# A change to a kernel

A Trainium2 kernel in raw Bass. Each change is traced through the code before it is run; then its result is given, and at the end why.

## The inputs

From the reference program:

~~~python
kernel_name = 'mk_decoder_preln_d4_seqx_r8_5f64c3'
~~~

The reference program's inputs, by name, type and shape:

~~~text
x: float32 [4, 512, 128]
ctx_1024: float32 [4, 77, 128]
mask_BxS2_bk1: bool [4, 77]
L0_attn_W_qkv: float32 [128, 2048]
L0_attn_W_z: float32 [128, 1024]
L0_attn_W_b: float32 [128, 16]
L0_attn_W_a: float32 [128, 16]
L0_attn_dt_bias: float32 [16]
L0_attn_A_log: float32 [16]
L0_attn_conv_w: float32 [2048, 4]
L0_attn_norm_w: float32 [64]
L0_attn_W_out: float32 [1024, 128]
L0_xattn_Wq: float32 [128, 128]
L0_xattn_bq: float32 [128]
L0_xattn_Wk: float32 [128, 128]
L0_xattn_bk: float32 [128]
L0_xattn_Wv: float32 [128, 128]
L0_xattn_bv: float32 [128]
L0_xattn_Wo: float32 [128, 128]
L0_xattn_bo: float32 [128]
L0_ffn_gate_w: float32 [16, 128]
L0_ffn_gate_bias: float32 [16]
L0_ffn_w1: float32 [16, 64, 128]
L0_ffn_w2: float32 [16, 128, 64]
L0_ffn_w3: float32 [16, 64, 128]
L0_ffn_ws1: float32 [64, 128]
L0_ffn_ws2: float32 [128, 64]
L0_ffn_ws3: float32 [64, 128]
L1_attn_c_attn_w: float32 [384, 128]
L1_attn_c_attn_b: float32 [384]
L1_attn_q2l_w: float32 [32, 8]
L1_attn_q2l_b: float32 [32]
L1_attn_kv2l_w: float32 [32, 8]
L1_attn_kv2l_b: float32 [32]
L1_attn_l2o_w: float32 [8, 32]
L1_attn_l2o_b: float32 [8]
L1_attn_wqk_w: float32 [32, 32]
L1_attn_wqk_b: float32 [32]
L1_attn_cproj_w: float32 [128, 128]
L1_attn_cproj_b: float32 [128]
L1_xattn_Wq: float32 [128, 128]
L1_xattn_bq: float32 [128]
L1_xattn_Wk: float32 [128, 128]
L1_xattn_bk: float32 [128]
L1_xattn_Wv: float32 [128, 128]
L1_xattn_bv: float32 [128]
L1_xattn_Wo: float32 [128, 128]
L1_xattn_bo: float32 [128]
L1_ffn_router_DE: float32 [128, 8]
L1_ffn_w1_eDF: float32 [8, 128, 352]
L1_ffn_w3_eDF: float32 [8, 128, 352]
L1_ffn_w2_eFD: float32 [8, 352, 128]
L1_ffn_ws1_DF: float32 [128, 352]
L1_ffn_ws3_DF: float32 [128, 352]
L1_ffn_ws2_FD: float32 [352, 128]
L2_attn_Wk: float32 [128, 128]
L2_attn_Wq: float32 [128, 128]
L2_attn_Wv: float32 [128, 128]
L2_attn_Wo: float32 [128, 128]
L2_attn_bo: float32 [128]
L2_attn_kln_g: float32 [8]
L2_attn_kln_b: float32 [8]
L2_attn_qln_g: float32 [8]
L2_attn_qln_b: float32 [8]
L2_xattn_Wq: float32 [128, 1024]
L2_xattn_Wkv: float32 [128, 2048]
L2_xattn_Wo: float32 [1024, 128]
L2_xattn_bo: float32 [128]
L2_ffn_Wq: float32 [128, 512]
L2_ffn_Wk: float32 [128, 512]
L2_ffn_Wv: float32 [128, 512]
L2_ffn_Wqa: float32 [128, 64]
L2_ffn_Wqb: float32 [64, 512]
L2_ffn_Wka: float32 [128, 64]
L2_ffn_Wkb: float32 [64, 512]
L2_ffn_Wg1a: float32 [128, 16]
L2_ffn_Wg1b: float32 [16, 512]
L2_ffn_bg1: float32 [512]
L2_ffn_Wg2a: float32 [128, 16]
L2_ffn_Wg2b: float32 [16, 512]
L2_ffn_bg2: float32 [512]
L2_ffn_We: float32 [128, 4]
L2_ffn_Wga: float32 [128, 64]
L2_ffn_Wgb: float32 [64, 512]
L2_ffn_norm_w: float32 [64]
L2_ffn_Wo: float32 [512, 128]
L3_attn_W_in: float32 [512, 128]
L3_attn_conv_w: float32 [256, 1, 4]
L3_attn_conv_b: float32 [256]
L3_attn_W_ssm: float32 [258, 256]
L3_attn_A_log: float32 [2]
L3_attn_D_skip: float32 [2]
L3_attn_dt_bias: float32 [2]
L3_attn_W_out: float32 [128, 256]
L3_xattn_weight: float32 [128, 128]
L3_xattn_kp_w: float32 [128, 128]
L3_xattn_kp_b: float32 [128]
L3_ffn_ln_w: float32 [128]
L3_ffn_ln_b: float32 [128]
L3_ffn_router_w: float32 [128, 8]
L3_ffn_gate_w: float32 [8, 128, 256]
L3_ffn_up_w: float32 [8, 128, 256]
L3_ffn_down_w: float32 [8, 256, 128]
L3_ffn_sh_gate: float32 [128, 256]
L3_ffn_sh_up: float32 [128, 256]
L3_ffn_sh_down: float32 [256, 128]
~~~

## The kernel

This version passes the check below. Parts that the changes do not touch are left out, as marked.

~~~python
from contextlib import ExitStack
import numpy as np
import concourse.bass as bass
from concourse import mybir
F32 = mybir.dt.float32
I32 = mybir.dt.int32
BF16 = mybir.dt.bfloat16
U8 = mybir.dt.uint8
ALU = mybir.AluOpType
ACT = mybir.ActivationFunctionType
AX = mybir.AxisListType.X
P = 128
B, T, D = 4, 512, 128
NT = T // P
S2 = 77
OUT = 7
STAGES = list(range(12))
class Core:
# ... lines 19 to 32 left out
        self.psum = ctx.enter_context(nc.psum_tensor("psum", [P, 8, 512], F32))
    def sb(self, name, shape, dt=F32):
        return self.ctx.enter_context(self.nc.sbuf_tensor(name, shape, dt))
    def pass_sem(self, name):
        s = self.ctx.enter_context(self.nc.semaphore(name))
        self.pass_sems.append(s.num)
        return s
    def sem(self, name):
        s = self.half.enter_context(self.nc.semaphore(name))
        self.half_sems.append(s.num)
# ... lines 43 to 54 left out
    def bank(self, n):
        return self.psum[:, n, :]
    def warm(self, pe, count, bank=OUT):
        for _ in range(count):
            pe.matmul(self.bank(bank), self.ident_bf[:, :], self.ident_bf[:, :].unsqueeze(1).to_broadcast([P, NT, P]),
                      start=True, stop=True)
    def project(self, pe, features, weight, first=True, last=True):
        for t in range(NT):
            ins = pe.matmul(self.psum[:, OUT, t * P:(t + 1) * P], features[:, t * P:(t + 1) * P], weight,
                            start=first and t == 0, stop=last, skip_group_check=True)
        return ins
class Chain:
    def __init__(self, engine, sem, count=0):
        self.engine, self.sem, self.count = engine, sem, count
# ... lines 69 to 72 left out
def newton_rsqrt(dve, chain, v, y, t):
    chain.link(dve.tensor_scalar(y.bitcast(I32), v.bitcast(I32), 1, None, ALU.arith_shift_right))
    chain.link(dve.tensor_scalar(y.bitcast(I32), y.bitcast(I32), -1, 0x5F3759DF, ALU.mult, ALU.add))
    for last in (False, False, True):
        chain.link(dve.scalar_tensor_tensor(out=t, in0=y, scalar=-0.5, in1=y, op0=ALU.mult, op1=ALU.mult))
        chain.link(dve.tensor_tensor(t, t, v, ALU.mult))
        chain.link(dve.scalar_tensor_tensor(out=t if last else y, in0=t, scalar=0.5 if last else 1.5, in1=y,
                                            op0=ALU.add, op1=ALU.mult))
    chain.link(dve.tensor_tensor(y, y, t, ALU.add))
class Norm:
# ... lines 83 to 106 left out
    def block(self, add, bias=None, keep=False, norm=True, turn=True, scale=None, shift=None, src=None, eps=1e-5):
        m, nc, u, h, k = self.m, self.m.nc, self.uses, self.turns, self.keeps
        src = m.x if src is None else src
        with nc.Block(no_gpsimd_drain=True) as block:
            @block.scalar
            def _(act):
                for half in range(2 if turn else 0):
                    act.wait_ge(self.xn_turned, 2 * h + half + 1)
                    act.activation(m.xnT[:, half * 2 * P:(half + 1) * 2 * P], m.psum[:, half, 0:2 * P], ACT.Identity,
                                   scale=1.0 if scale is None else scale,
                                   bias=0.0 if shift is None else shift)
            @block.tensor
            def _(pe):
                if norm:
                    m.warm(pe, 9, 2)
                    pe.wait_ge(self.chain, self.links + bool(add) + 9)
                    m.warm(pe, 6, 2)
                for half in range(2 if turn else 0):
                    for t in range(2):
                        pe.wait_ge(self.xn_ready, NT * u + 2 * half + t + 1)
                        ins = pe.transpose(m.psum[:, half, t * P:(t + 1) * P], m.xn[:, 2 * half + t, :], m.ident)
# ... lines 128 to 154 left out
        self.turns += bool(turn)
        self.keeps += bool(keep)
        self.biases += bias is not None
def rank_experts(dve, chain, score, cmp, cmp2, lower, rank, E):
# ... lines 159 to 161 left out
    chain.link(dve.tensor_tensor(cmp, of_j, of_e, ALU.is_ge))
# ... lines 163 to 166 left out
def experts_stage(m, name, w, E, inter, route, weigh_output):
# ... lines 168 to 176 left out
    first = {g: min(n for n, t in enumerate(tiles) if t[0] == g) for g in range(groups)}
    last = {g: max(n for n, t in enumerate(tiles) if t[0] == g) for g in range(groups)}
    N = len(tiles)
    with ExitStack() as ctx:
# ... lines 181 to 202 left out
        with nc.Block(no_gpsimd_drain=True) as block:
            @block.tensor
            def _(pe):
# ... lines 206 to 209 left out
                def spread(g):
                    if g == 0:
                        if weigh_output:
                            m.warm(pe, 18, 4)
                        pe.wait_ge(gate_ready, 1)
                        for t in range(NT):
                            ins = pe.transpose(m.psum[0:E, 6, t * P:(t + 1) * P], gate[:, t, :], m.ident)
                        ins.then_inc(gate_turned, 1)
                        pe.wait_ge(gateT_ready, 1)
                    if g >= 2:
                        if weigh_output:
                            pe.wait_ge(hidden_ready, first[g - 2] + 1)
# ... lines 222 to 240 left out
                for n in range(N + 1):
                    if n < N:
# ... lines 243 to 246 left out
                        elif n == first[0]:
                            spread(0)
                            spread(1)
                        elif g is not None and n == first[g] and g + 1 < groups:
# ... lines 251 to 255 left out
            def _(act):
# ... lines 257 to 265 left out
                for n in range(N):
                    if n == first[0]:
                        act.wait_ge(gate_turned, 1)
                        act.activation(gateT[:, :], m.psum[0:E, 6, :], ACT.Copy).then_inc(gateT_ready, 1)
                    silu_of(n)
            @block.vector
            def _(dve):
# ... lines 273 to 276 left out
                def weigh_input(g):
                    dve.wait_ge(spread_ready, g + 1)
                    if g >= 2:
                        dve.wait_ge(up_ready, last[g - 2] + 1)
                    dve.tensor_tensor(gated[:, g % 2, :], m.xnT[:, :], m.bank(4 + g % 2),
                                      ALU.mult).then_inc(gated_ready, 1)
                for n in range(N):
                    g, _, r = tiles[n]
                    if not weigh_output:
                        if n == first[0]:
                            weigh_input(0)
                            weigh_input(1)
                        elif g is not None and n == first[g] and g + 1 < groups:
# ... lines 290 to 302 left out
def route_grouped(m, lower16, lower4, bias):
    E, G = 16, 4
    def route(dve, chain, logits, work, cmp, gate, gate_ready):
# ... lines 306 to 308 left out
        chain.link(dve.tensor_reduce(group[:, :, 0:G], biased.rearrange("p t (g e) -> p t g e", g=G), AX, ALU.max))
        rank_experts(dve, chain, group[:, :, 0:G], cmp[:, 0, :, 0:G, 0:G], cmp[:, 1, :, 0:G, 0:G],
                     lower4, rank[:, :, 0:G], G)
        chain.link(dve.tensor_scalar(keep[:, :, 0:G], rank[:, :, 0:G], 2.0, None, ALU.is_lt))
        kept = keep[:, :, 0:G].unsqueeze(3).to_broadcast([P, NT, G, E // G])
        grouped = lambda a: a.rearrange("p t (g e) -> p t g e", g=G)
        chain.link(dve.tensor_tensor(grouped(biased), grouped(biased), kept, ALU.mult))
        chain.link(dve.tensor_scalar(group[:, :, 0:G], keep[:, :, 0:G], 1e30, -1e30, ALU.mult, ALU.add))
        chain.link(dve.tensor_tensor(grouped(biased), grouped(biased),
                                     group[:, :, 0:G].unsqueeze(3).to_broadcast([P, NT, G, E // G]), ALU.add))
# ... lines 319 to 322 left out
def route_top1(m, lower):
    E = 8
# ... lines 325 to 331 left out
H = 16
HD = D // H
def cross_attention_stage(m, name, w):
    nc = m.nc
    cut = [(0, 6), (6, 12), (12, 16)]
    with ExitStack() as ctx:
# ... lines 338 to 343 left out
        prob = sb("prob", [P, NT, H, S2])
# ... lines 345 to 347 left out
        mixed = sb("mixed", [P, T])
# ... lines 349 to 352 left out
        scores_ready = sem("scores")
# ... lines 354 to 360 left out
        mixed_ready = sem("mixed")
        chain_sem = sem("chain")
        with nc.Block(no_gpsimd_drain=True) as block:
            @block.tensor
            def _(pe):
# ... lines 366 to 371 left out
                for t in range(NT):
                    base = 3 * (t % 2)
                    if t >= 2:
                        pe.wait_ge(shifted, t - 1)
                    for n, (a, b) in enumerate(cut):
                        ins = pe.matmul(m.psum[:, base + n, 0:(b - a) * S2], qT[:, t * P:(t + 1) * P],
                                        k_heads[:, a:b, :].rearrange("p h s -> p (h s)"),
                                        start=True, stop=True)
                    ins.then_inc(scores_ready, 1)
                for t in range(NT):
                    pe.wait_ge(exps_ready, t + 1)
                    m.warm(pe, 6)
                    pe.wait_ge(probs_ready, t + 1)
                    m.warm(pe, 4)
                for h in range(H + 2):
                    if h < H:
                        if h >= 2:
                            pe.wait_ge(copied_dve if h % 2 == 0 else copied_act, h // 2)
                        for t in range(NT):
                            ins = pe.transpose(m.psum[0:S2, h % 2, t * P:(t + 1) * P],
                                               prob[:, t, h, :], m.ident)
# ... lines 393 to 399 left out
                pe.wait_ge(mixed_ready, 1)
                m.project(pe, mixed[:, :], w["wo"])
            @block.scalar
            def _(act):
# ... lines 404 to 406 left out
                for t in range(NT):
                    act.wait_ge(shifted, t + 1)
                    act.activation(prob[:, t, :, :], prob[:, t, :, :], ACT.Exp,
                                   scale=float(HD) ** -0.5).then_inc(exps_ready, 1)
                for h in range(1, H, 2):
# ... lines 412 to 414 left out
                    act.activation(turned[:, h % 3, :], m.psum[0:S2, h % 2, :], ACT.Copy).then_inc(copied_act, 1)
                act.wait_ge(mixed_psum, H)
                act.activation(mixed[:, :], m.bank(6), ACT.Copy).then_inc(mixed_ready, 1)
            @block.vector
            def _(dve):
                chain = Chain(dve, chain_sem)
                def normalise_tile(dve, chain, t):
                    dve.wait_ge(exps_ready, t + 1)
                    chain.link(dve.tensor_reduce(total[:, t, :], prob[:, t, :, :], AX, ALU.add))
                    chain.link(dve.reciprocal(total[:, t, :], total[:, t, :]))
                    dve.tensor_tensor(prob[:, t, :, :], prob[:, t, :, :],
# ... lines 426 to 433 left out
                        v[:, r:H:4, 8 * r:8 * r + 8],
                        m.psum[0:S2, 2, 0:D].rearrange("p (q r d) -> p q r d", r=4, d=HD)[:, :, r, :],
                        w["bv"].rearrange("p (q r d) -> p q r d", r=4, d=HD)[:, :, r, :], ALU.add)
                ins.then_inc(k_heads_ready, 1)
                for t in range(NT):
                    dve.wait_ge(scores_ready, t + 1)
                    base = 3 * (t % 2)
                    part = lambda n: m.psum[:, base + n, 0:(cut[n][1] - cut[n][0]) * S2].rearrange(
                        "p (h s) -> p h s", s=S2)
                    for n, (a, b) in enumerate(cut):
                        ins = dve.tensor_reduce(peak[:, t, a:b], part(n), AX, ALU.max)
                    chain.link(ins)
                    for n, (a, b) in enumerate(cut):
                        ins = dve.tensor_tensor(prob[:, t, a:b, :], part(n),
                                                peak[:, t, a:b].unsqueeze(2).to_broadcast([P, b - a, S2]),
                                                ALU.subtract)
                    ins.then_inc(shifted, 1)
                    if t >= 1:
                        normalise_tile(dve, chain, t - 1)
                normalise_tile(dve, chain, NT - 1)
                for h in range(0, H, 2):
                    dve.wait_ge(head_turned, h + 1)
                    if h >= 3:
                        dve.wait_ge(mixed_psum, h - 2)
                    dve.tensor_copy(turned[:, h % 3, :], m.psum[0:S2, h % 2, :]).then_inc(copied_dve, 1)
def stage_l0_xattn(m):
    cross_attention_stage(m, "l0_xattn", m.weights("l0_xattn"))
def stage_l1_xattn(m):
    cross_attention_stage(m, "l1_xattn", m.weights("l1_xattn"))
def causal_attention(m, name, q_of, k_of, head_of, v, ones_of, shared, mixed):
    nc = m.nc
    G, R, W, SLOTS = 4, 4, 32, 3
# ... lines 466 to 476 stand in the diff
        peak = sb("peak", [P, G, NT, R])
        coarse = sb("coarse", [P, 2, NT, R], BF16)
        shift = sb("shift", [P, 2, NT, R, W])
        shiftT = sb("shiftT", [P, G, T], BF16)
        prob = sb("prob", [P, SLOTS, R, T])
        inverse = sb("inverse", [P, T])
        one_bf = sb("one_bf", [P, P], BF16)
        cleared = sem("cleared")
        scores_ready = sem("scores")
        peak_ready = sem("peak")
        coarse_ready = sem("coarse")
        shift_ready = sem("shift")
        shift_psum = sem("shift_psum")
        shiftT_ready = sem("shiftT")
        shifted_psum = sem("shifted")
        exps_ready = sem("exps")
        causal = sem("causal")
# ... lines 494 to 514 stand in the diff
                                      k_of(g)[quad(r), 0:(i + 1) * P], start=True, stop=False)
                        for r in range(R):
                            ins = pe.matmul(m.psum[:, base + r, i * P:(i + 1) * P], m.ident_bf[:, :], m.later_bf[:, :],
# ... lines 518 to 560 stand in the diff
            def _(act):
                for n, (kind, g, i) in enumerate(steps):
# ... lines 563 to 594 stand in the diff
                        dve.tensor_copy(coarse[:, g % 2, :, :], peak[:, g, :, :]).then_inc(coarse_ready, 1)
                        dve.wait_ge(coarse_ready, g + 1)
                        if g == 0:
                            dve.wait_ge(cleared, 1)
                        dve.tensor_copy(shift[:, g % 2, :, :, 0], coarse[:, g % 2, :, :])
# ... lines 600 to 606 stand in the diff
                    dve.wait_ge(inverse_ready, 1 if shared else g + 1)
                    dve.tensor_tensor(mixed[:, 0 if shared else g, :], m.bank(mix_bank(g)), inverse[:, :],
                                      ALU.mult).then_inc(mixed_ready, 1)
def stage_l1_attn(m):
    nc, w = m.nc, m.weights("l1_attn")
    G, name = 4, "l1_attn"
    with ExitStack() as ctx:
        sb = lambda n, shape, dt=F32: ctx.enter_context(nc.sbuf_tensor(f"{name}_{n}", shape, dt))
        sem = lambda n: m.sem(f"{name}_{n}")
        q = sb("q", [P, G, T])
        k = sb("k", [P, G, T])
        v = sb("v", [P, NT, H, 32])
        mixed = sb("mixed", [P, G, T])
        pre = ExitStack()
        psb = lambda n, shape, dt=F32: pre.enter_context(nc.sbuf_tensor(f"{name}_{n}", shape, dt))
        qkv = psb("qkv", [P, 3, T])
        latent = psb("latent", [P, 2, T])
        turned = psb("rotated", [P, 2, T])
        qkv_psum = sem("qkv_psum")
        qkv_ready = sem("qkv_ready")
        lat_psum = sem("lat_psum")
        lat_ready = sem("lat_ready")
        rot_psum = sem("rot_psum")
        rot_ready = sem("rot_ready")
        wqk_psum = sem("wqk_psum")
        wqk_read = sem("wqk_read")
        v_psum = sem("v_psum")
        v_read = sem("v_read")
        chain_sem = sem("pre_chain")
        with nc.Block(no_gpsimd_drain=True) as block:
            @block.tensor
            def _(pe):
                for n in range(3):
                    pe.matmul(m.bank(n), w["qkv"][:, n, :], m.xnT[:, :], start=True,
                              stop=True).then_inc(qkv_psum, 1)
                for n in range(2 * G + 2):
                    if n < 2 * G:
                        pe.wait_ge(qkv_ready, n // G + 1)
                        if n >= 2:
                            pe.wait_ge(lat_ready, n - 1)
                        pe.matmul(m.bank(3 + n % 2), w["q2l" if n < G else "kv2l"][:, n % G, :],
                                  qkv[:, n // G, :], start=True, stop=True).then_inc(lat_psum, 1)
                    if 1 <= n <= 2 * G:
# ... lines 650 to 654 left out
                    if 2 <= n < G + 2:
# ... lines 656 to 668 left out
            def _(act):
# ... lines 670 to 673 left out
                for n in range(2 * G):
# ... lines 675 to 677 left out
                    act.activation(latent[:, n % 2, :], m.bank(3 + n % 2), ACT.Identity,
                                   bias=w["q2l_b" if n < G else "kv2l_b"]).then_inc(lat_ready, 1)
            @block.vector
            def _(dve):
                chain = Chain(dve, chain_sem)
                for n in range(2 * G + 1):
                    if n < 2 * G:
                        dve.wait_ge(lat_ready, n + 1)
                        dve.wait_ge(rot_psum, n + 1)
                        if 2 <= n < G:
                            dve.wait_ge(wqk_psum, n - 1)
                        out = turned[:, n % 2, :] if n < G else k[:, n - G, :]
                        chain.link(dve.tensor_tensor(out, m.bank(5), m.const["sin"], ALU.mult))
                        if n >= G:
                            tmp = mixed[:, n - G, :]
# ... lines 693 to 696 left out
                    if 1 <= n <= G:
# ... lines 698 to 707 left out
        causal_attention(m, name, lambda g: q[:, g, :], lambda g: k[:, g, :], lambda g, r: 4 * g + r, v,
                         lambda g: m.const["ones"][:, 0:32], False, mixed)
        y_psum = sem("y_psum")
        y_ready = sem("y_ready")
        with nc.Block(no_gpsimd_drain=True) as block:
            @block.tensor
            def _(pe):
                for g in range(G):
                    ins = pe.matmul(m.bank(6), w["l2o"][:, g, :], mixed[:, g, :], start=g == 0, stop=g == G - 1)
# ... lines 717 to 723 left out
def stage_l2_attn(m):
    nc, w, name = m.nc, m.weights("l2_attn"), "l2_attn"
    with ExitStack() as ctx:
# ... lines 727 to 731 left out
        mixed = sb("mixed", [P, 1, T])
# ... lines 733 to 746 left out
        with nc.Block(no_gpsimd_drain=True) as block:
            @block.tensor
            def _(pe):
# ... lines 750 to 754 left out
                for link in (4, 6, 11):
                    pe.wait_ge(chain_sem, link)
                    m.warm(pe, 7, 5)
                pe.wait_ge(chain_sem, 17)
                m.warm(pe, 4, 5)
                pe.wait_ge(c_ready, 1)
                for n in range(2):
                    for t in range(NT):
                        ins = pe.transpose(m.psum[:, 3 + n, t * P:(t + 1) * P], c[:, n, t, :], m.ident)
# ... lines 764 to 773 left out
            def _(dve):
                chain = Chain(dve, chain_sem)
                chain.link(dve.memset(v[:, :, :, :], 0.0))
                for n, column in enumerate((w["k_g"], w["k_b"])):
# ... lines 778 to 805 left out
        causal_attention(m, name, lambda g: q[:, :], lambda g: k[:, g, :], lambda g, r: 4 * r + g, v,
                         lambda g: w["ones_of"][:, g, :], True, mixed)
        with nc.Block(no_gpsimd_drain=True) as block:
            @block.tensor
            def _(pe):
                m.project(pe, mixed[:, 0, :], w["wo"])
def stage_l2_xattn(m):
    nc, w, name = m.nc, m.weights("l2_xattn"), "l2_xattn"
    W, J = 64, 8
    limit = 5.0 * W ** 0.5
    with ExitStack() as ctx:
# ... lines 817 to 822 left out
        prob = sb("prob", [S2, 3, T])
        rec = sb("reciprocal", [P, 2, T])
        mixed = sb("mixed", [P, 2, T])
# ... lines 826 to 831 left out
        prob_ready = sem("prob")
        pair_psum = sem("pair")
        mixed_ready = sem("mixed")
        out_done = sem("out")
        chain_sem = sem("chain")
        with nc.Block(no_gpsimd_drain=True) as block:
            @block.tensor
            def _(pe):
# ... lines 840 to 856 left out
                def mix(h):
                    j, half = divmod(h, 2)
                    pe.wait_ge(prob_ready, h + 1)
                    if half == 0 and j >= 2:
                        pe.wait_ge(mixed_ready, j - 1)
                    a = 2 * (j % 2)
                    pe.matmul(m.bank(a), v[:, j, half, :], prob[:, h % 3, :], start=half == 0, stop=half == 1)
                    pe.matmul(m.bank(a + 1), m.const["halves"][0:S2, half, :], prob[:, h % 3, :],
                              start=half == 0, stop=half == 1).then_inc(pair_psum, 1)
                def project(j):
                    pe.wait_ge(mixed_ready, j + 1)
                    m.project(pe, mixed[:, j % 2, :], w["wo"][:, j, :], j == 0, j == J - 1).then_inc(out_done, 1)
# ... lines 869 to 880 left out
            def _(act):
                def query(j):
# ... lines 883 to 885 left out
                    act.activation(q[:, j % 2, :], m.bank(4), ACT.Copy).then_inc(q_ready, 1)
                query(0)
                for h in range(H):
# ... lines 889 to 893 left out
                    act.activation(prob[:, h % 3, :], clipped[:, h % 2, :], ACT.Exp,
                                   scale=W ** -0.5).then_inc(prob_ready, 1)
            @block.vector
            def _(dve):
                chain = Chain(dve, chain_sem)
                def quotient(dve, chain, j):
                    a = 2 * (j % 2)
                    dve.wait_ge(pair_psum, 2 * j + 2)
                    chain.link(dve.reciprocal(rec[:, j % 2, :], m.bank(a + 1)))
                    if j >= 2:
                        dve.wait_ge(out_done, j - 1)
                    dve.tensor_tensor(mixed[:, j % 2, :], m.bank(a), rec[:, j % 2, :],
                                      ALU.mult).then_inc(mixed_ready, 1)
                chain.link(dve.memset(v[:, :, :, :], 0.0))
                dve.wait_ge(kv_psum, 1)
                for half in range(2):
                    rows = m.const["halves_rows"][:, half:half + 1]
                    for n, (a, b) in enumerate(((0, 6), (6, 8))):
# ... lines 912 to 939 left out
def stage_l3_attn(m):
    nc, w, name = m.nc, m.weights("l3_attn"), "l3_attn"
    NH, NS = 2, 64
    with ExitStack() as ctx:
# ... lines 944 to 976 left out
        mixed = sem("mixed")
        y_ready = sem("y")
        chain_sem, act_chain = sem("chain"), sem("act_chain")
        last = lambda i: T - i * P
        with nc.Block(no_gpsimd_drain=True) as block:
            @block.tensor
            def _(pe):
# ... lines 984 to 986 left out
                m.warm(pe, 14)
                pe.wait_ge(xs_ready, NH)
                for n, cols in ((4, w["w_b"]), (5, w["w_c"])):
                    for c in range(NH):
                        pe.matmul(m.bank(n), cols[:, c, :], xs[:, c, :], start=c == 0, stop=c == NH - 1)
# ... lines 992 to 996 left out
                for c in range(NH):
                    for t in range(NT):
                        ins = pe.transpose(m.psum[:, c, t * P:(t + 1) * P], xs[:, c, t * P:(t + 1) * P], m.ident)
                    ins.then_inc(x_turned, 1)
                m.warm(pe, 10)
                pe.wait_ge(dt_logged, 1)
                m.warm(pe, 12)
# ... lines 1004 to 1006 left out
                for n in range(2 * NT + 1):
                    if n < 2 * NT:
                        h, i = divmod(n, NT)
# ... lines 1010 to 1012 left out
                        for k in range(i, NT):
                            pe.matmul(m.psum[:, bank, (k - i) * P:last(i)],
                                      m.const["after"] if k == i else m.const["ones"],
                                      a_from[:, h, k, 0:last(k)], start=k == i, stop=k == NT - 1)
                        rows = slice(NS * h, NS * h + NS)
                        pe.matmul(m.psum[:, bank + 1, 0:last(i)], bT[rows, i * P:(i + 1) * P],
                                  cT[rows, i * P:T], start=True, stop=True).then_inc(sums_psum, 1)
                    if n >= 1:
                        h, i = divmod(n - 1, NT)
                        pe.wait_ge(mix_ready, n)
                        pe.matmul(m.psum[:, 4 + h, i * P:T], xd[:, i, h, :], mix[:, (n - 1) % 2, 0:last(i)],
                                  start=i == 0, stop=i == NT - 1).then_inc(mixed, 1)
# ... lines 1025 to 1028 left out
            def _(act):
                chain = Chain(act, act_chain)
                for c in range(NH):
                    act.wait_ge(in_psum, c + 1)
                    act.activation(xpad[:, c, 3:3 + T], m.bank(c), ACT.Copy).then_inc(x_ready, 1)
# ... lines 1034 to 1041 left out
                act.activation(bT[:, :], m.bank(4), ACT.Copy)
                act.activation(cT[:, :], m.bank(5), ACT.Copy).then_inc(bc_ready, 1)
# ... lines 1044 to 1046 left out
                for n in range(2 * NT):
# ... lines 1048 to 1050 left out
                    act.activation(decay[:, n % 2, 0:last(n % NT)], m.psum[:, 2 * (n % 2), 0:last(n % NT)],
                                   ACT.Exp).then_inc(decay_ready, 1)
            @block.vector
            def _(dve):
# ... lines 1055 to 1067 left out
                for h in range(NH):
                    for k in range(NT):
                        ins = dve.tensor_scalar(a_from[:, h, k, 0:last(k)], m.const["upto"][:, 0:last(k)],
# ... lines 1071 to 1078 left out
                def output(h):
                    dve.wait_ge(mixed, NT * (h + 1))
# ... lines 1081 to 1085 left out
                for n in range(2 * NT):
                    i = n % NT
                    d = decay[:, n % 2, 0:last(i)]
# ... lines 1089 to 1091 left out
                    if n >= 2:
                        dve.wait_ge(mixed, n - 1)
                    dve.tensor_tensor(mix[:, n % 2, 0:last(i)], d, m.psum[:, 2 * (n % 2) + 1, 0:last(i)],
# ... lines 1095 to 1099 left out
def stage_l3_xattn(m):
    nc, w, name = m.nc, m.weights("l3_xattn"), "l3_xattn"
    with ExitStack() as ctx:
# ... lines 1103 to 1113 left out
        with nc.Block(no_gpsimd_drain=True) as block:
            @block.tensor
            def _(pe):
                pe.wait_ge(taps_ready, 1)
                for n, key in enumerate(("kernel_re", "kernel_re2", "kernel_im")):
# ... lines 1119 to 1128 left out
                for n in range(2):
                    for f in range(2):
                        m.project(pe, w["inverse"][:, 2 * n + f, :], prod[:, n, f, :], n + f == 0, n + f == 2)
            @block.scalar
            def _(act):
                act.wait_ge(wave_psum, 1)
                act.activation(kernel_f[:, 0:2, :, :],
                               m.bank(0).rearrange("p (a f d) -> p a f d", a=2, d=D), ACT.Copy)
                act.activation(kernel_f[:, 2, :, :],
                               m.psum[:, 1, 0:2 * D].rearrange("p (f d) -> p f d", d=D),
                               ACT.Copy).then_inc(kernel_ready, 1)
# ... lines 1140 to 1153 left out
def stage_l2_ffn(m):
    nc, w, name = m.nc, m.weights("l2_ffn"), "l2_ffn"
    NV, E, F, W, KD = 5, 4, 4, 64, 512
    HH = 2 * F
    with ExitStack() as ctx:
# ... lines 1159 to 1166 left out
        msb = lambda n, shape, dt=F32: mid.enter_context(nc.sbuf_tensor(f"{name}_{n}", shape, dt))
# ... lines 1168 to 1196 left out
        with nc.Block(no_gpsimd_drain=True) as block:
# ... lines 1198 to 1206 left out
            def _(act):
                act.wait_ge(low_psum, 1)
                act.activation(low_a[:, :], m.bank(0), ACT.Copy)
# ... lines 1210 to 1213 left out
            def _(dve):
# ... lines 1215 to 1224 left out
                chain.link(dve.reciprocal(top[:, :], top[:, :]))
# ... lines 1226 to 1253 left out
        DVE_READS = [j for j, u in enumerate(UNITS) if u in ("g1", "g2", "k2", "share")]
        ACT_READS = [j for j in range(NU) if j not in DVE_READS]
        def read(n):
            t, j = divmod(n, NU)
            reads, s = (DVE_READS, by_dve) if j in DVE_READS else (ACT_READS, by_act)
            return s, t * len(reads) + reads.index(j) + 1
        head = lambda h: slice(W * (h % 2), W * (h % 2) + W)
        tok = lambda t: slice(t * P, (t + 1) * P)
        with nc.Block(no_gpsimd_drain=True) as block:
            @block.tensor
            def _(pe):
# ... lines 1265 to 1277 left out
                def k2_turn(bank):
                    for f in range(F):
                        ins = pe.transpose(bank[:, tok(f)], k2[:, tok(f)], m.ident)
                    return ins
                for t in range(NT):
# ... lines 1283 to 1288 left out
                    m.warm(pe, 10)
# ... lines 1290 to 1322 left out
                    def output(f):
# ... lines 1324 to 1333 left out
                        for half in range(2):
                            h = 2 * f + half
                            ins = pe.matmul(m.psum[head(half), OUT, 0:P], v[:, W * h:W * h + W], att[:, h, :],
                                            start=t == 0, stop=True, skip_group_check=True)
# ... lines 1338 to 1350 left out
                    for f in range(F if t < NT - 1 else 0):
# ... lines 1352 to 1359 left out
                        first = 3 + 2 * (f % 2)
                        for n in range(NV):
                            dst = m.psum[:, first, tok(n)] if n < 4 else m.psum[:, first + 1, 0:P]
# ... lines 1363 to 1365 left out
            def _(pool):
                pool.memset(state[:, :, :, :], 0.0)
                for t in range(NT):
# ... lines 1369 to 1372 left out
                    pool.tensor_tensor(diag[:, :, :], over(m.ident), of(share), ALU.mult)
# ... lines 1374 to 1376 left out
                    pool.tensor_tensor(after_e[:, :, :], over(m.const["after"]), of(own),
                                       ALU.mult).then_inc(masks_ready, 1)
# ... lines 1379 to 1395 left out
            def _(act):
                chain = Chain(act, act_chain)
                def take(t, j, out, func=ACT.Copy, scale=1.0):
# ... lines 1399 to 1401 left out
                def copy_out(t, f):
                    act.wait_ge(o_psum, F * t + f + 1)
                    act.activation(outT[:, f, tok(t)], m.psum[:, OUT, 0:P], ACT.Copy).then_inc(o_read, 1)
                for t in range(NT):
# ... lines 1406 to 1423 left out
                    def exponentials(f):
# ... lines 1425 to 1430 left out
                        for sign, out, done in ((-1.0 / 16, kg, kg_ready), (1.0 / 16, qg, None)):
# ... lines 1432 to 1434 left out
                            if done is not None:
                                ins.then_inc(done, 1)
# ... lines 1437 to 1450 left out
            def _(dve):
                chain = Chain(dve, main_chain)
                for t in range(NT):
# ... lines 1454 to 1472 left out
                    chain.link(dve.reciprocal(k2_sum[:, :], k2_sum[:, :]))
# ... lines 1474 to 1515 left out
                    for f in range(F if t < NT - 1 else 0):
# ... lines 1517 to 1520 left out
                        first = 3 + 2 * (f % 2)
                        for half in range(2):
                            rows, cols = head(half), slice(W * half, W * half + W)
                            new = m.psum[rows, first, :].rearrange("p (e s) -> p e s", s=P)[:, :, cols]
                            last = m.psum[rows, first + 1, cols]
                            if t == 0:
                                dve.tensor_copy(state[rows, f, 0:4, cols], new)
                                ins = dve.tensor_copy(state[rows, f, 4, cols], last)
                            else:
                                dve.tensor_tensor(state[rows, f, 0:4, cols], state[rows, f, 0:4, cols], new, ALU.add)
                                ins = dve.tensor_tensor(state[rows, f, 4, cols], state[rows, f, 4, cols], last, ALU.add)
# ... lines 1532 to 1590 left out
def stage_l0_attn(m):
    nc, w, name = m.nc, m.weights("l0_attn"), "l0_attn"
    HV, W, F, L = 16, 64, 4, 6
# ... lines 1594 to 1597 left out
    with ExitStack() as ctx:
# ... lines 1599 to 1602 left out
        msb = lambda n, shape, dt=F32: mid.enter_context(nc.sbuf_tensor(f"{name}_{n}", shape, dt))
# ... lines 1604 to 1647 left out
        tok = lambda t: slice(t * P, (t + 1) * P)
        with nc.Block(no_gpsimd_drain=True) as block:
            @block.tensor
            def _(pe):
# ... lines 1652 to 1664 left out
                def turn_v(i):
# ... lines 1666 to 1668 left out
                    for t in range(NT):
                        ins = pe.transpose(m.psum[:, 2 + i % 2, tok(t)], vT[:, i % 2, tok(t)], m.ident)
                    ins.then_inc(v_turned, 1)
                def spread(i):
                    if i == 0:
                        pe.wait_ge(rs_ready, 1)
                        for t in range(NT):
                            ins = pe.transpose(m.psum[0:HV, 6, tok(t)], rs[:, t, :], m.ident)
# ... lines 1677 to 1711 left out
            def _(act):
# ... lines 1713 to 1719 left out
                for n in range(C + 4):
                    if n < C:
# ... lines 1722 to 1724 left out
                        act.activation(xpad[:, n % 2, 3:3 + T], m.bank(n % 2), ACT.Copy).then_inc(x_ready, 1)
# ... lines 1726 to 1732 left out
                    if n == NEWTON + 1:
                        act.wait_ge(rs_turned, 1)
                        act.activation(rsT[:, :], m.psum[0:HV, 6, :], ACT.Copy).then_inc(rsT_ready, 1)
                    if n >= 11 and n - 11 < 8:
                        i = n - 11
                        act.wait_ge(v_turned, i + 1)
                        act.activation(v[:, :, i * P:(i + 1) * P], by_tile(m.bank(2 + i % 2)),
                                       ACT.Copy).then_inc(v_copied, 1)
                act.activation(a_exp[:, :], w["a_log"], ACT.Exp)
                act.activation(g_log[:, :, :], g_log[:, :, :], ACT.Ln).then_inc(logged, 1)
                for f in range(F):
                    act.wait_ge(k_turned, f + 1)
                    act.activation(k[:, :, tok(f)], by_tile(m.bank(2 + f % 2)), ACT.Copy).then_inc(k_copied, 1)
# ... lines 1746 to 1810 left out
        part = msb("part", [P, 2, 4, 2, W])
# ... lines 1812 to 1830 left out
        part_ready = sem("part")
# ... lines 1832 to 1864 left out
        with nc.Block(no_gpsimd_drain=True) as block:
            @block.tensor
            def _(pe):
# ... lines 1868 to 1879 left out
                def turn(n, pairs):
                    for p in pairs:
                        pe.wait_ge(part0_ready, unit(n, p) + 1)
                        for i in range(2):
                            for b in BLOCKS:
                                ins = pe.matmul(m.psum[b, 4 + p % 2, W * i:W * i + W], part0[b, p % 2, i, :],
                                                w["ident_blocks"][b, :], start=True, stop=True)
                        ins.then_inc(a_turned, 1)
# ... lines 1888 to 2012 left out
            def _(act):
# ... lines 2014 to 2041 left out
                def corrected(n, pairs):
                    for p in pairs:
# ... lines 2044 to 2048 left out
                        act.activation(u_[:, p, :, :], m.psum[:, 6 + half, 256:384].rearrange("p (i v) -> p i v", i=2),
                                       ACT.Copy).then_inc(u_ready, 1)
# ... lines 2051 to 2061 left out
                def half_level(n, l):
                    b = LOW if l == L else slice(0, P)
                    for p in range(4):
# ... lines 2065 to 2067 left out
                        act.activation(ax[b, p, :, :], m.psum[b, p, 0:P].rearrange("p (i t) -> p i t", i=2),
                                       ACT.Copy).then_inc(ax_ready, 1)
# ... lines 2070 to 2138 left out
            def _(dve):
# ... lines 2140 to 2161 left out
                def turn(n, pairs):
                    one = w["ident_blocks"].unsqueeze(1).to_broadcast([P, 2, W])
                    for p in pairs:
                        u = unit(n, p)
                        dve.wait_ge(part0_ready, u + 1)
                        if n >= 2:
                            dve.wait_ge(xx_psum, at(n - 2, L, p))
                        dve.tensor_tensor(xx[:, n % 2, p, XT, :, :], one, part0[:, p % 2, :, :], ALU.subtract)
                        dve.wait_ge(a_turned, u + 1)
                        dve.tensor_tensor(xx[:, n % 2, p, X, :, :], one, heads(m.psum[:, 4 + p % 2, 0:P]),
                                          ALU.subtract).then_inc(x0_ready, 1)
# ... lines 2173 to 2235 left out
                for n in range(STEPS + 1):
                    last = n >= 1
# ... lines 2238 to 2343 left out
def program(nc, x_in, context, context_mask, x_out, packed, places):
    with ExitStack() as ctx:
# ... lines 2346 to 2368 left out
        m.ident = m.const["ident"]
# ... lines 2370 to 2394 left out
        with nc.Fori(0, B) as b:
# ... lines 2396 to 2398 left out
            with nc.Block(no_gpsimd_drain=True) as block:
# ... lines 2400 to 2409 left out
                def _(pe):
                    pe.wait_ge(ctx_loaded, 32)
                    pe.transpose(m.psum[:, 0, 0:S2], ctx_rows[:, :], m.ident[0:S2, 0:S2]).then_inc(ctx_turned, 1)
# ... lines 2413 to 2475 left out
def constants():
# ... lines 2477 to 2497 left out
    inverse = np.concatenate([back_re, back_im]).reshape(4, P, T).transpose(1, 0, 2)
# ... lines 2499 to 2504 left out
    parts = [("centred", (i[:, None] <= i[None, :]) - in_half[:, None]),
# ... lines 2506 to 2513 left out
def tiles_of(a, rows=P):
    n = -(-a.shape[0] // rows)
    out = np.zeros((P, n, a.shape[1]), np.float32)
    for t in range(n):
        part = a[t * rows:(t + 1) * rows]
# ... lines 2519 to 2642 left out
    for n, parts in lay_out(i).items():
# ... lines 2644 to 2652 left out
~~~

## The check

Each version is built for the chip and then run in the instruction-level simulator with its race detector on. The run must end, and the outputs must be finite and agree with the reference within bounds. A version can fail by a data race, a semaphore race, a deadlock, NaN or inf, wrong values, a read of memory that it has not written, or a refusal by the build. The simulator fills memory that was never written with NaN and refuses most reads of bytes that still belong to an earlier tile. The race detector takes semaphore waits and drains, with what follows from them, as order. Queue order serves between TensorE's matmuls and transposes, except in the row-tile case below; on another engine it does not order a compute instruction's write after an earlier compute instruction's read, whatever the distance. It also counts as data races, when nothing orders them, two engines on one PSUM bank and 32-partition quadrant, reads included; two matmuls from different row tiles of one tiling mode into one bank and quadrant; and two Pool instructions in which different Q7 cores both read or both write the same 16 partitions, the cores being counted from each operand's start partition. A wait on an engine's compute instruction covers its earlier compute instructions. Most reads of SBUF or PSUM bytes last written under another tensor's name are refused, padding included.

## Change 1, to the kernel above

~~~diff
--- before.py
+++ after.py
@@ -466,11 +466,13 @@
     quad = lambda r: slice(W * r, W * r + W)
     steps = []
     for g in range(G):
-        for i in range(NT):
+        for i in reversed(range(NT)):
             steps.append(("scores", g, i))
-            if g > 0 and i == 1:
+            if g > 0 and i == 2:
                 steps.append(("turn", g - 1, 0))
-    steps.append(("turn", G - 1, 0))
+    parts = [[(0, 0)], [(1, 0), (3, 3 * P)], [(2, 0)]]
+    units = [(g, part) for g in range(G) for part in parts]
+    diagonals = [sum(len(part) for _, part in units[0:u + 1]) for u in range(len(units))]
     with ExitStack() as ctx:
         sb = lambda n, shape, dt=F32: ctx.enter_context(nc.sbuf_tensor(f"{name}_{n}", shape, dt))
         sem = lambda n: m.sem(f"{name}_{n}")
@@ -494,21 +496,31 @@
         group_mixed = sem("group_mixed")
         inverse_ready = sem("inverse")
         mixed_ready = sem("mixed")
-        U = G * NT
+        U = len(units)
         mix_bank = lambda g: 4 if shared else 4 + 2 * (g % 2)
         def wait_consumed(pe, n):
             kind, g, i = steps[n]
             if kind == "scores":
-                pe.wait_ge(peak_ready, NT * g + i + 1)
+                pe.wait_ge(peak_ready, NT * g + NT - i)
             else:
                 pe.wait_ge(shiftT_ready, g + 1)
+        def used(part):
+            return max(c + T - j * P for j, c in part)
         with nc.Block(no_gpsimd_drain=True) as block:
             @block.tensor
             def _(pe):
+                def turn(g, bank):
+                    pe.wait_ge(shift_ready, g + 1)
+                    for t in range(NT):
+                        ins = pe.transpose(m.psum[:, bank, t * P:(t + 1) * P],
+                                           shift[:, g % 2, t, :, :].rearrange("p r w -> p (r w)"), m.ident)
+                    ins.then_inc(shift_psum, 1)
+                m.warm(pe, 8, 0)
                 for n, (kind, g, i) in enumerate(steps):
                     base = 4 * (n % 2)
                     if n >= 2:
                         wait_consumed(pe, n - 2)
+                        m.warm(pe, 3 if i == NT - 1 else 1, base)
                     if kind == "scores":
                         for r in range(R):
                             pe.matmul(m.psum[:, base + r, 0:(i + 1) * P], q_of(g)[quad(r), i * P:(i + 1) * P],
@@ -518,43 +530,44 @@
                                             start=False, stop=True)
                         ins.then_inc(scores_ready, 1)
                     else:
-                        pe.wait_ge(shift_ready, g + 1)
-                        for t in range(NT):
-                            ins = pe.transpose(m.psum[:, base, t * P:(t + 1) * P],
-                                               shift[:, g % 2, t, :, :].rearrange("p r w -> p (r w)"), m.ident)
-                        ins.then_inc(shift_psum, 1)
+                        turn(g, base)
                 def shifted(u):
-                    g, j = divmod(u, NT)
+                    g, part = units[u]
                     if u == 0:
-                        for n in (len(steps) - 2, len(steps) - 1):
-                            wait_consumed(pe, n)
+                        wait_consumed(pe, len(steps) - 1)
+                        m.warm(pe, 3, 0)
                         pe.wait_ge(cleared, 2)
                     else:
                         pe.wait_ge(exps_ready, u)
-                    for r in range(R):
-                        pe.matmul(m.psum[:, r, 0:T - j * P], k_of(g)[quad(r), j * P:(j + 1) * P],
-                                  q_of(g)[quad(r), j * P:T], start=True, stop=False)
-                    for r in range(R):
-                        ins = pe.matmul(m.psum[:, r, 0:T - j * P], one_bf[W * r:W * r + 2, :],
-                                        shiftT[W * r:W * r + 2, g, j * P:T], start=False, stop=True)
+                    for j, c in part:
+                        for r in range(R):
+                            pe.matmul(m.psum[:, r, c:c + T - j * P], k_of(g)[quad(r), j * P:(j + 1) * P],
+                                      q_of(g)[quad(r), j * P:T], start=True, stop=False)
+                        for r in range(R):
+                            ins = pe.matmul(m.psum[:, r, c:c + T - j * P], one_bf[W * r:W * r + 2, :],
+                                            shiftT[W * r:W * r + 2, g, j * P:T], start=False, stop=True)
                     ins.then_inc(shifted_psum, 1)
                 def mix(u):
-                    g, j = divmod(u, NT)
-                    pe.wait_ge(causal, u + 1)
-                    if not shared and j == 0 and g >= 2:
+                    g, part = units[u]
+                    pe.wait_ge(causal, diagonals[u])
+                    if u == 0:
+                        pe.wait_ge(shiftT_ready, G)
+                    if not shared and u % len(parts) == 0 and g >= 2:
                         pe.wait_ge(mixed_ready, g - 1)
-                    first = u == 0 if shared else j == 0
-                    last = u == U - 1 if shared else j == NT - 1
-                    for n in range(2):
-                        for r in range(R):
-                            lhsT = v[:, j, head_of(g, r), :] if n == 0 else ones_of(g)
-                            ins = pe.matmul(m.psum[quad(r), mix_bank(g) + n, j * P:T], lhsT,
-                                            prob[:, u % SLOTS, r, 0:T - j * P], start=first, stop=last,
-                                            skip_group_check=True)
+                    for j, c in part:
+                        for n in range(2):
+                            for r in range(R):
+                                lhsT = v[:, j, head_of(g, r), :] if n == 0 else ones_of(g)
+                                ins = pe.matmul(m.psum[quad(r), mix_bank(g) + n, j * P:T], lhsT,
+                                                prob[:, u % SLOTS, r, c:c + T - j * P],
+                                                start=j == 0 and (g == 0 or not shared), stop=True, skip_group_check=True)
                     ins.then_inc(group_mixed, 1)
                 for u in range(U + 2):
                     if u < U:
                         shifted(u)
+                    if u == 0:
+                        wait_consumed(pe, len(steps) - 2)
+                        turn(G - 1, 4)
                     if u >= 2:
                         mix(u - 2)
             @block.scalar
@@ -563,32 +576,35 @@
                     if kind == "turn":
                         act.wait_ge(shift_psum, g + 1)
                         act.activation(shiftT[:, g, :], m.bank(4 * (n % 2)), ACT.Copy).then_inc(shiftT_ready, 1)
-                for u in range(U):
-                    j = u % NT
+                for u, (g, part) in enumerate(units):
                     act.wait_ge(shifted_psum, u + 1)
                     if u >= SLOTS:
                         act.wait_ge(group_mixed, u - SLOTS + 1)
-                    act.activation(prob[:, u % SLOTS, :, 0:T - j * P], m.psum[:, 0:R, 0:T - j * P],
+                    act.activation(prob[:, u % SLOTS, :, 0:used(part)], m.psum[:, 0:R, 0:used(part)],
                                    ACT.Exp).then_inc(exps_ready, 1)
+                    if u == 0:
+                        act.wait_ge(shift_psum, G)
+                        act.activation(shiftT[:, G - 1, :], m.bank(4), ACT.Copy).then_inc(shiftT_ready, 1)
             @block.gpsimd
             def _(pool):
                 pool.memset(shift[:, :, :, :, :], 0.0).then_inc(cleared, 1)
                 pool.memset(one_bf[:, :], 1.0).then_inc(cleared, 1)
-                for u in range(U):
+                for u, (g, part) in enumerate(units):
                     pool.wait_ge(exps_ready, u + 1)
-                    block_ = prob[:, u % SLOTS, :, 0:P]
-                    pool.affine_select(out=block_, in_=block_, pattern=[[0, R], [1, P]], compare_op=ALU.is_ge,
-                                       fill=0.0, base=0, channel_multiplier=-1).then_inc(causal, 1)
+                    for j, c in part:
+                        block_ = prob[:, u % SLOTS, :, c:c + P]
+                        pool.affine_select(out=block_, in_=block_, pattern=[[0, R], [1, P]], compare_op=ALU.is_ge,
+                                           fill=0.0, base=0, channel_multiplier=-1).then_inc(causal, 1)
             @block.vector
             def _(dve):
                 for n, (kind, g, i) in enumerate(steps):
                     if kind != "scores":
                         continue
                     base = 4 * (n % 2)
-                    dve.wait_ge(scores_ready, NT * g + i + 1)
+                    dve.wait_ge(scores_ready, NT * g + NT - i)
                     dve.tensor_reduce(peak[:, g, i, :], m.psum[:, base:base + R, 0:(i + 1) * P], AX, ALU.max,
                                       negate=True).then_inc(peak_ready, 1)
-                    if i == NT - 1:
+                    if i == 0:
                         dve.wait_ge(peak_ready, NT * (g + 1))
                         if g >= 2:
                             dve.wait_ge(shift_psum, g - 1)
@@ -600,7 +616,7 @@
                         dve.tensor_tensor(shift[:, g % 2, :, :, 1], peak[:, g, :, :], coarse[:, g % 2, :, :],
                                           ALU.subtract).then_inc(shift_ready, 1)
                 for g in range(G - 1 if shared else 0, G):
-                    dve.wait_ge(group_mixed, NT * (g + 1))
+                    dve.wait_ge(group_mixed, len(parts) * (g + 1))
                     if g >= 1 and not shared:
                         dve.wait_ge(mixed_ready, g)
                     dve.reciprocal(inverse[:, :], m.bank(mix_bank(g) + 1)).then_inc(inverse_ready, 1)
~~~

### Trace

1. Hunks, in order.
 - Steps hunk: `i` runs 3,2,1,0; the turn step of `g-1` follows `i == 2`; the last turn leaves `steps`; `parts`, `units`, `diagonals` are new.
 - PE hunk: U becomes 12; `wait_consumed` uses `NT * g + NT - i`; `used(part)`, helper `turn(g, bank)`, and warm matmuls into bank 0 or `base` are added.
 - Shifted/mix hunk: a unit may hold two blocks j at column offsets c in banks 0-3 and in `prob`; `causal` is waited by `diagonals[u]`; start/stop flags change; `turn(G - 1, 4)` runs after `shifted(0)`.
 - ACT and Pool hunk: exp over `0:used(part)`; `shiftT[:, 3]` is copied from bank 4 after the first exp; one affine_select per (j, c).
 - DVE hunks: `scores_ready` count, tail at `i == 0`, `group_mixed` count `3*(g+1)`.

2. Steps by hand. n0-3: g0 i=3,2,1,0. n4,5: g1 i=3,2; n6 turn 0; n7,8: i=1,0. n9,10; n11 turn 1; n12,13. n14,15; n16 turn 2; n17,18 (g3 i=1,0). Length 19. Bases: even n uses banks 0-3, odd n banks 4-7. Turns 0 and 2 use bank 0, turn 1 uses bank 4. ACT reads `m.bank(4 * (n % 2))`, the same banks.

3. Do the counts match the reversed order? PE increments `scores_ready` in issue order, so (g,i) is number 4g+(4-i). For i=3 that is 4g+1, for i=0 it is 4g+4; DVE waits exactly this and increments `peak_ready` in the same order. `wait_consumed` for n=4 (waited at n=6) asks peak_ready ≥ 5, which is g1 i=3. Counts agree.

4. Reuse of banks in the steps. Step 8 (banks 0-3) waits turn 0 by shiftT_ready ≥ 1; step 13 (banks 4-7) waits shiftT_ready ≥ 2; step 18 waits ≥ 3. The warm follows `wait_consumed(pe, n - 2)` and stays in bank `base`, while DVE may be reading the other four banks of step n-1. No shared bank. The first `m.warm(pe, 8, 0)` precedes step 0, which writes bank 0 at that same point with no wait, at the head of a new Block; nothing inside this block has touched bank 0 before it.

5. Does the warm upset accumulation? It is `start=True, stop=True` over a whole bank, followed by scores with `start=True`, which clears the bits again, as the Trainium skill's PSUM page describes for a first matmul. Warm uses all 128 rows, scores use a 32-row tile: not two row tiles of one tiling mode. The mixed pattern already occurs between the scores matmul and the `m.ident_bf` matmul in one bank. The score groups' `stop=True` matmul writes only their last P columns; a later start over such a bank already happened between n=2 and n=4 before the change.

6. DVE tail at i == 0. It waits peak_ready ≥ 4(g+1), all four peaks. For g=2 it waits shift_psum ≥ 1 (turn 0, n6), for g=3 ≥ 2 (turn 1, n11): both come before that group's last scores in the PE queue. Those waits also order the rewrite of `shift[:, g % 2]` and, through shift_ready, of `coarse`. No cycle: turn 0 at n6 needs shift_ready 1, produced after n3.

7. Entry to the units. `shifted(0)` waits peak_ready ≥ 16 (n18), so DVE is finished with banks 0-3 and also with n17's banks 4-7; turn 2's read was waited at n18. The warm in bank 0 is covered. `cleared` ≥ 2 covers one_bf. shiftT[:,0] was waited at step 8.

8. Late turn. PE: wait peak_ready ≥ 15, then shift_ready ≥ 4, transposes into bank 4, shift_psum becomes 4. ACT: shifted_psum ≥ 1, exp of unit 0, exps_ready 1, then shift_psum ≥ 4, copy, shiftT_ready 4. Deadlock? PE's turn waits only on DVE, and DVE waits on nothing from the units before that. `shifted(1)` needs exps_ready 1, issued before ACT's wait. No cycle.
 Bank 4 is next written by mix(0) (mix_bank 4 in both modes), and `pe.wait_ge(shiftT_ready, G)` precedes it. The first reader of shiftT[:,3] is unit 9, behind mix(0) in the PE queue, so it is ordered too.

9. Packed unit u=1, part [(1,0),(3,384)]: cols 0:384 and 384:512 of banks 0-3, both inside 512 fp32. The second `start=True` clears bits of the bank, not data; the (1,0) pair has already finished both its matmuls. Row tile r goes only to bank r in both blocks, with K=32 and K=2 operands starting at 32r, so no two row tiles share a bank. used: 512 for u=0, 512 for u=1, 256 for u=2; every column that exp reads was written by that unit.

10. Pool. Increments per unit 1,2,1; diagonals 1,3,4,5,7,8,... up to 16. Each select covers `c:c + P`: for j=3, columns 384:512, keeping col ≥ partition. Operands begin at partition 0, so cores own the same partitions each time. mix(1) waits causal ≥ 3, after both selects; it follows exps_ready and so orders ACT's unmasked columns too.

11. prob slots: ACT at u=3 waits group_mixed ≥ 1 (mix(0)), u=11 waits ≥ 9 (mix(8)). `group_mixed` rises once per mix, on the last matmul. PE issues mix(u-2) after shifted(u): at u=3 ACT needs mix(0), issued at PE's u=2. It progresses, and the loop to U+2 drains mix(10), mix(11).

12. Mix flags. j=0 is first in each group and writes columns 0:512 of each quadrant with start, setting all bits; then j=1, 3, 2 add to j*P:T with start False. `stop=True` each time: the PSUM page says last_mm has no observable effect, and skip_group_check is given. Shared: start only at g=0, j=0; later j=0 blocks add onto set bits. Is the start per quadrant? Each r writes its own quadrant of banks mix_bank and mix_bank+1, so no start wipes a neighbour. The sum is the same with another order of terms.

13. Group reuse. Unshared g=2 at u=6: `u % 3 == 0`, waits mixed_ready ≥ 1, after DVE read banks 4 and 5. DVE waits group_mixed ≥ 3(g+1), i.e. 3,6,9,12; shared waits 12 = U. Banks 6-7 for g=1 had their last reader at n17, consumed.

14. Weighing. Counts, slots, banks and flags close. The riskiest new access is the late transpose into bank 4, shared with the first mix; `pe.wait_ge(shiftT_ready, G)` closes it. Remaining doubt lies with repeated `stop=True` and the warm matmuls over the banks of the score groups. The version is expected to pass.

Verdict before the run: it passes the check (chance of passing: 88 in 100).

### Result

The version passed the check.

## Why change 1 passed

A near version failed with a data race:

~~~text
PsumBankConflict: PSUM bank conflict (core 0): PE WRITE(psum) and the earlier DVE READ(psum) both use PSUM bank 5, partitions 0-31, and nothing orders them: the earlier instruction is DVE instruction #910 and engine PE is only synchronized with DVE instructions through #909.
Prior Instruction I-9055 : DVE Reciprocal wait:S[l1_attn_group_mixed]>=1 out=[dt.float32@l1_attn_inverse_set:[[512, 128], [1, 128]]] in=[dt.float32@psum_set+2560:[[4096, 128], [1, 128]]]  update:S[l1_attn_inverse]++1
[cut]
~~~

From that version to this one:

~~~diff
--- before.py
+++ after.py
@@ -474,5 +474,4 @@
     units = [(g, part) for g in range(G) for part in parts]
     diagonals = [sum(len(part) for _, part in units[0:u + 1]) for u in range(len(units))]
-    whole = [(0, 0, 1), (1, 1, 2), (2, 2, 3), (2, 3, 4)]
     with ExitStack() as ctx:
         sb = lambda n, shape, dt=F32: ctx.enter_context(nc.sbuf_tensor(f"{name}_{n}", shape, dt))
@@ -555,5 +554,5 @@
                         pe.wait_ge(shiftT_ready, G)
                     if not shared and u % len(parts) == 0 and g >= 2:
-                        pe.wait_ge(mixed_ready, NT * (g - 1))
+                        pe.wait_ge(mixed_ready, g - 1)
                     for j, c in part:
                         for n in range(2):
@@ -617,16 +616,12 @@
                         dve.tensor_tensor(shift[:, g % 2, :, :, 1], peak[:, g, :, :], coarse[:, g % 2, :, :],
                                           ALU.subtract).then_inc(shift_ready, 1)
-                done = 0
                 for g in range(G - 1 if shared else 0, G):
-                    for n, first, last in whole:
-                        cols = slice(first * P, last * P)
-                        done += 1
-                        dve.wait_ge(group_mixed, len(parts) * g + n + 1)
-                        if done > NT:
-                            dve.wait_ge(mixed_ready, done - NT)
-                        dve.reciprocal(inverse[:, cols], m.psum[:, mix_bank(g) + 1, cols]).then_inc(inverse_ready, 1)
-                        dve.wait_ge(inverse_ready, done)
-                        dve.tensor_tensor(mixed[:, 0 if shared else g, cols], m.psum[:, mix_bank(g), cols],
-                                          inverse[:, cols], ALU.mult).then_inc(mixed_ready, 1)
+                    dve.wait_ge(group_mixed, len(parts) * (g + 1))
+                    if g >= 1 and not shared:
+                        dve.wait_ge(mixed_ready, g)
+                    dve.reciprocal(inverse[:, :], m.bank(mix_bank(g) + 1)).then_inc(inverse_ready, 1)
+                    dve.wait_ge(inverse_ready, 1 if shared else g + 1)
+                    dve.tensor_tensor(mixed[:, 0 if shared else g, :], m.bank(mix_bank(g)), inverse[:, :],
+                                      ALU.mult).then_inc(mixed_ready, 1)
 def stage_l1_attn(m):
     nc, w = m.nc, m.weights("l1_attn")
~~~

The easiest place to break is the normalisation's read of the mixing banks. For g=0, `mix` fills banks 4 and 5 through three units (j=0, then 1 and 3, then 2). DVE must not touch those banks until all three are done. The line that ensures it is `dve.wait_ge(group_mixed, len(parts) * (g + 1))`, which is 3, 6, 9, 12; in the shared mode it is only 12, the full U.

The near version took column blocks from `whole` and waited `len(parts) * g + n + 1`, which is 1 for its first block. The message shows that Reciprocal waiting `l1_attn_group_mixed>=1` and reading 128 columns at psum+2560, the start of bank 5 (5 × 512). The PE writer is not named; likely it is mix(1)'s `ones_of(g)` matmul. It waits on causal ≥ 3 and on nothing from DVE. Its columns, from 128 on, are disjoint from the 0:128 read.

The deciding rule, in the message and on the Trainium skill's PSUM page, goes by bank and 32-partition quadrant, not address. There disjoint columns collide too, so on a chip the near version could raise the collision error and read wrong data where the two accesses overlap in time (not run).

For reuse, mix(6) waits mixed_ready ≥ 1, after DVE's reads of banks 4 and 5.

The trace in hindsight. Step 13 decided it: the 3, 6, 9, 12 waits before each group's first read are what the near version lacked, while its mixed_ready wait at u=6 was only scaled to its four increments per group. Step 14 ranked the late bank 4 transpose as riskiest, a different place from the near version's fault; `pe.wait_ge(shiftT_ready, G)` does close it. Step 4's first warm rests on the boundary before the Block, whose code is not printed. The result settles, for this build and simulator only, the doubt over repeated `stop=True` and the warm matmuls.

To carry over. When a reader of an accumulating PSUM bank is split into column blocks or its wait is lowered, check that no later matmul still writes that bank and quadrant without waiting for the read: finished columns do not make the read safe.
